# A change to a kernel

A Trainium2 kernel in Tile. Each change is traced through the code before it is run; then its result is given, and at the end why.

## The inputs

From the reference program:

~~~python
kernel_name = 'mk_perceiver_d2_seqx_r4_0c5ecc'
~~~

The reference program's inputs, by name, type and shape:

~~~text
x: float32 [16, 64, 256]
ctx_768: float32 [16, 1601, 192]
L0_xattn_wq: float32 [256, 256]
L0_xattn_bq: float32 [256]
L0_xattn_wk: float32 [192, 256]
L0_xattn_bk: float32 [256]
L0_xattn_wv: float32 [192, 256]
L0_xattn_bv: float32 [256]
L0_xattn_wo: float32 [256, 256]
L0_xattn_bo: float32 [256]
L0_attn_norm_w: float32 [256]
L0_attn_Wq: float32 [256, 1024]
L0_attn_Wkv: float32 [256, 1024]
L0_attn_Wout: float32 [512, 256]
L0_attn_q_gamma: float32 [16, 64]
L0_attn_k_gamma: float32 [8, 64]
L0_ffn_w1: float32 [256, 1024]
L0_ffn_b1: float32 [1024]
L0_ffn_w2: float32 [1024, 256]
L0_ffn_b2: float32 [256]
L1_xattn_Wq: float32 [256, 512]
L1_xattn_Wk: float32 [192, 512]
L1_xattn_Wv: float32 [192, 512]
L1_xattn_Wo: float32 [512, 256]
L1_xattn_bo: float32 [256]
L1_attn_t_k: float32 [256, 256]
L1_attn_t_v: float32 [256, 256]
L1_attn_t_q: float32 [256, 256]
L1_attn_W1: float32 [64, 256]
L1_attn_b1: float32 [64]
L1_attn_W2: float32 [256, 64]
L1_attn_b2: float32 [256]
L1_ffn_ln_gamma: float32 [256]
L1_ffn_ln_beta: float32 [256]
L1_ffn_router_w: float32 [8, 256]
L1_ffn_gate_up_w: float32 [8, 1536, 256]
L1_ffn_down_w: float32 [8, 256, 768]
L1_ffn_shared_gate_up_w: float32 [512, 256]
L1_ffn_shared_down_w: float32 [256, 256]
~~~

## The kernel

This version passes the check below. Parts that the changes do not touch are left out, as marked.

~~~python
import math
from contextlib import ExitStack
import concourse.bass as bass
import concourse.tile as tile
from concourse import mybir
from concourse._compat import with_exitstack
from concourse.bass_utils import run_bass_kernel_spmd
from concourse.masks import make_identity
F32 = mybir.dt.float32
I32 = mybir.dt.int32
BF16 = mybir.dt.bfloat16
AF = mybir.ActivationFunctionType
ALU = mybir.AluOpType
AX = mybir.AxisListType
PSUM = bass.MemoryType.PSUM
P = 128
B, N, D = 16, 64, 256
NT = B * N // P
S, DC = 1601, 192
DH = DC // 2
NCH = (S + P - 1) // P
SA = 801
SP = NCH * P
HALF = 7 * P
SCORES = [(0, 448), (896, 1249), (448, 896), (1249, 1601)]
PARTS = [(0, 401), (400, 801), (801, 1201), (1201, 1601)]
CHUNKS = [(0, 4), (4, 7), (7, 10), (10, 13)]
NE, FE, FS = 8, 768, 256
# ... lines 29 to 35 stand in the diff
F32_MAX = 3.4028234663852886e38
C_BQ, C_BK, C_BV, C_NORM, C_B1, C_GAMMA, C_BETA, C_GQ, C_GK, C_END = 0, 2, 4, 6, 8, 16, 18, 20, 28, 32
ERF_P = [
    -2.72614225801306e-10,
    2.77068142495902e-08,
    -2.10102402082508e-06,
    -5.69250639462346e-05,
    -7.34990630326855e-04,
    -2.95459980854025e-03,
    -1.60960333262415e-02,
]
# ... lines 47 to 55 left out
class Perceiver:
    def __init__(self, tc, ctx, a, out):
        self.tc, self.nc, self.a, self.out = tc, tc.nc, a, out
        self.pool = ctx.enter_context(tc.tile_pool(name="resident", bufs=1))
        self.small = ctx.enter_context(tc.tile_pool(name="small", bufs=4))
        self.turn = 0
    def evacuate(self, out, in_):
        self.turn += 1
        if self.turn % 2:
# ... lines 65 to 67 left out
    def load(self, pool, shape, src, tag):
        t = pool.tile(shape, F32, tag=tag, name=tag)
        self.nc.sync.dma_start(t, src)
        return t
    def token_tiles(self):
        return [self.pool.tile([P, D], F32, tag=f"xn{t}", name=f"xn{t}") for t in range(NT)]
# ... lines 74 to 80 left out
    def add_row(self, t, row):
        self.nc.gpsimd.tensor_tensor(self.x[t], self.x[t], self.rows[:, row, :], ALU.add)
# ... lines 83 to 86 left out
    def start(self):
        nc, a, pool = self.nc, self.a, self.pool
        self.x = [pool.tile([P, D], F32, tag=f"x{t}", name=f"x{t}") for t in range(NT)]
        self.load_x(0)
        self.wq = self.load(pool, [P, 2, D], a["x0_wq"].rearrange("(k p) n -> p k n", p=P), "wa")
        self.cols = self.load(pool, [P, C_END], a["cols"], "cols")
        self.wk = self.load(pool, [P, 2, D], a["x0_wk"].rearrange("(k p) n -> p k n", p=P), "wb")
# ... lines 94 to 97 left out
    def start_later(self):
        nc, a, pool = self.nc, self.a, self.pool
        self.wv = self.load(pool, [P, 2, D], a["x0_wv"].rearrange("(k p) n -> p k n", p=P), "wc")
        for t in range(1, NT):
            self.load_x(t)
        self.rows = pool.tile([P, 3, D], F32, tag="rows", name="rows")
        nc.gpsimd.dma_start(
            self.rows.rearrange("p r d -> p (r d)"), a["rows"].partition_broadcast(P)
        )
        self.wo = self.load(pool, [P, 2, D], a["x0_wo"].rearrange("(k p) n -> p k n", p=P), "wd")
    def cross0(self, later, make):
        nc, tc, a = self.nc, self.tc, self.a
        units = 2 * B
        with ExitStack() as ctx:
            sb = ctx.enter_context(tc.tile_pool(name="c0", bufs=2))
            one = ctx.enter_context(tc.tile_pool(name="c0q", bufs=1))
            ps_s = ctx.enter_context(tc.tile_pool(name="c0s", bufs=1, space=PSUM))
            ps_p = ctx.enter_context(tc.tile_pool(name="c0p", bufs=2, space=PSUM))
            pi = one.tile([P, 1], I32, tag="pi", name="pi")
# ... lines 117 to 126 left out
            parts = [one.tile([P, 4, 32], BF16, tag=f"m{i}", name=f"m{i}") for i in range(2)]
            for t in parts:
# ... lines 129 to 135 left out
            mv = one.tile([P, NT, 2], F32, tag="mv", name="mv")
            rs = one.tile([P, NT], F32, tag="rs", name="rs")
            q = [one.tile([P, B, P], F32, tag=f"q{c}", name=f"q{c}") for c in range(2)]
            xns, xts = {}, {}
            def moments(t0, t1):
# ... lines 141 to 144 left out
                var = self.small.tile([P, NT], F32, tag="var", name="var", bufs=2)[:, t0:t1]
                nc.vector.tensor_scalar(var, mv[:, t0:t1, 1], LN_EPS, None, ALU.add)
                self.inverse_root(rs[:, t0:t1], var)
            def norm(t):
                xns[t] = sb.tile([P, D], F32, tag="xn", name="xn", bufs=1)
                nc.vector.tensor_scalar(
                    xns[t], self.x[t], mv[:, t, 0:1], rs[:, t : t + 1], ALU.subtract, ALU.mult
                )
            def by_width(t):
# ... lines 154 to 156 left out
                xts[t] = sb.tile([P, 2, P], F32, tag="xt", name="xt", bufs=1)
# ... lines 158 to 175 left out
            def load(b):
                main = sb.tile([P, SP], F32, tag="ctm0", name="ctm0")
                rest = sb.tile([P, HALF], F32, tag="ctr0", name="ctr0")
                nc.sync.dma_start(main, a["ctx_m"][b])
                nc.sync.dma_start(rest, a["ctx_h"][b])
                cts[b] = main, rest
            def rest_at(row):
                return slice(0, 64) if row < HALF else slice(64, 128), row % HALF
            def keys(u, n):
                (main, rest), c = cts[u // 2], slice(u % 2 * P, (u % 2 + 1) * P)
                parts = SCORES[2 * n : 2 * n + 2]
                made = [ps_p.tile([P, 512], F32, tag="tr", name="kv") for _ in parts]
                for ps, (lo, hi) in zip(made, parts):
# ... lines 189 to 191 left out
                for ps, (lo, hi) in zip(made, parts):
                    r, at = rest_at(lo)
                    nc.tensor.matmul(
                        ps[:, : hi - lo],
                        self.wk[r, 1, c],
                        rest[r, at : at + hi - lo],
# ... lines 198 to 200 left out
                for ps, (lo, hi) in zip(made, parts):
# ... lines 202 to 207 left out
            def values(u, n):
                (main, rest), c = cts[u // 2], slice(u % 2 * P, (u % 2 + 1) * P)
                groups = CHUNKS[n], CHUNKS[n + 2]
                made = [ps_p.tile([P, 4, P], F32, tag="tr", name="kv") for _ in groups]
                for ps, (lo, hi) in zip(made, groups):
# ... lines 213 to 221 left out
                for i in range(4):
                    for ps, (lo, hi) in zip(made, groups):
                        if lo + i < hi:
                            r, at = rest_at((lo + i) * P)
                            nc.tensor.matmul(
                                ps[:, i, :],
                                rest[r, at : at + P],
# ... lines 229 to 233 left out
                for ps, (lo, hi) in zip(made, groups):
# ... lines 235 to 238 left out
            def scores(u, pp, n, later):
# ... lines 240 to 253 left out
                nc.vector.tensor_reduce(
                    mxs[u, pp][:, :, n : n + 1], s[:, :, : hi - lo], AX.X, ALU.max
                )
            def maxima(u, pp):
                nm = self.small.tile([P, 2], F32, tag="nm", name="nm")
                nc.vector.tensor_reduce(nm, mxs.pop((u, pp)), AX.X, ALU.max, negate=True)
                to = parts[pp][:, 2 * pp : 2 * pp + 2, :]
                rest = self.small.tile([P, 2], F32, tag="rest", name="rest")
                nc.gpsimd.tensor_copy(to[:, :, 0], nm)
                nc.gpsimd.tensor_tensor(rest, nm, to[:, :, 0], ALU.subtract)
                nc.gpsimd.tensor_copy(to[:, :, 1], rest)
                nc.gpsimd.tensor_tensor(to[:, :, 2], rest, to[:, :, 1], ALU.subtract)
            def maxima_by_row(u, pp):
                if u not in mts:
                    mts[u] = sb.tile([P, P], BF16, tag="mt", name="mt", bufs=3)
                r = slice(64 * pp, 64 * pp + 64)
                ps = ps_s.tile([P, P], BF16, tag="x", name="x")
                nc.tensor.transpose(ps, parts[pp].rearrange("p j r -> p (j r)"), ident16)
                nc.vector.tensor_copy(mts[u][r, :], ps[r, :])
            def weights_fill(u, pp, n):
                lo, hi = CHUNKS[n]
                w = ps_s.tile([P, 2, 4, P], F32, tag="w", name="w")
                rows = [slice(32 * j, 32 * j + 32) for j in (2 * pp, 2 * pp + 1)]
                for k in range(lo, hi):
                    for i, r in enumerate(rows):
# ... lines 279 to 286 left out
                for i, r in enumerate(rows):
                    r = slice(r.start, r.start + 3)
                    nc.tensor.matmul(
                        w[:, i, : hi - lo, :],
                        ones16[r, :],
                        mts[u][r, :].unsqueeze(1).to_broadcast([3, hi - lo, P]),
# ... lines 293 to 297 left out
            def weights_exp(u, pp, n, w):
                lo, hi = CHUNKS[n]
                if (u, n) not in pts:
                    pts[u, n] = sb.tile([P, 4, 4, P], F32, tag="pt", name="pt", bufs=3)
# ... lines 302 to 324 left out
            def finish(u):
                b, c = u // 2, u % 2
                ps = ps_s.tile([P, 4, 32], F32, tag="x", name="x")
                nc.tensor.transpose(ps.rearrange("p j d -> p (j d)"), sums.pop(u), self.ident)
                den = self.small.tile([P, 4], F32, tag="den", name="den")
                nc.vector.reciprocal(den, ps[:, :, 16])
                to = att[b // 2][N * (b % 2) : N * (b % 2) + N, c * P : (c + 1) * P]
                to = to.rearrange("p (j e d) -> p j e d", j=4, e=2)
                for e in range(2):
                    r = slice(N * e, N * e + N)
                    nc.vector.tensor_tensor(
                        to[:, :, e, :],
                        ps[r, :, :16],
                        den[r, :].unsqueeze(2).to_broadcast([N, 4, 16]),
                        ALU.mult,
                    )
            def kv(name):
                return ps_p.tile([P, 512], F32, tag="tr", name=name)
            def due(t, first, period=1):
                u, m = divmod(t - first, 8)
                return (u, m) if 0 <= u < units and m % period == 0 else None
            with tc.manual_schedule():
                load(0)
# ... lines 348 to 353 left out
                load(1)
                for t in range(-4, 8 * units + 13):
                    made = []
                    def fill(t=t, made=made):
                        if d := due(t, 10):
                            u, m = d
                            made.append((u, (m + 1) % 2, m // 2))
                            made.append(weights_fill(*made[0]))
# ... lines 362 to 365 left out
                    if made:
                        weights_exp(*made[0], made[1])
# ... lines 368 to 376 left out
                    if (d := due(t, 20)) and d[1] == 0:
                        finish(d[0])
# ... lines 379 to 385 left out
                    if t == 4:
                        moments(1, NT)
                        self.add_row(0, 0)
                    n, m = divmod(t + 8, 32)
                    if 1 <= n < NT:
# ... lines 391 to 397 left out
                    if t % 16 == 4 and 20 <= t < 16 * B - 12:
                        load(t // 16 + 1)
# ... lines 400 to 412 left out
    def cross0_sums(self, t, pool, psum):
        m = psum("at")
# ... lines 415 to 418 left out
        self.ats[t] = pool.tile([P, 2, P], F32, tag="at0", name="at0", bufs=1)
# ... lines 420 to 428 left out
    def load_self(self, pool):
        nc, a = self.nc, self.a
        self.sq = self.load(pool, [P, 2, 1024], a["s_wq"].rearrange("(k p) n -> p k n", p=P), "sq")
        self.skv = self.load(
            pool, [P, 2, 1024], a["s_wkv"].rearrange("(k p) n -> p k n", p=P), "skv"
        )
        self.so = self.load(pool, [P, 4, D], a["s_wo"].rearrange("(k p) n -> p k n", p=P), "so")
# ... lines 436 to 442 left out
    def load_early(self, pool):
        nc, a = self.nc, self.a
        self.early = pool
        self.f1 = self.load(pool, [P, 2, 1024], a["f_w1"].rearrange("(k p) n -> p k n", p=P), "ut")
        self.f2 = self.load(pool, [P, 8, D], a["f_w2"].rearrange("(k p) n -> p k n", p=P), "ut")
        self.cns = [
            pool.tile([P, NCH, DC + 1], F32, tag=f"cn{i}", name=f"cn{i}", bufs=1) for i in range(2)
# ... lines 450 to 453 left out
    def load_context(self, b):
# ... lines 455 to 460 left out
        full = (NCH - 1) * P
        nc.sync.dma_start(
            self.cns[b % 2][:, : NCH - 1, :DC],
            a["ctx"][b, :full, :].rearrange("(k p) d -> p k d", p=P),
        )
        nc.sync.dma_start(self.cns[b % 2][: S - full, NCH - 1, :DC], a["ctx"][b, full:, :])
    def norm(self, pool, tag, t, scale, bias):
        mv = self.moments(t)
        var = self.small.tile([P, 1], F32, tag="var1", name="var1")
        self.nc.vector.tensor_scalar(var, mv[:, 1:2], scale, bias, ALU.mult, ALU.add)
# ... lines 471 to 479 left out
    def middle(self, make):
        nc, tc = self.nc, self.tc
        H = 8
        with ExitStack() as ctx:
            sb = ctx.enter_context(tc.tile_pool(name="sa", bufs=2, reuse_waits="tile"))
            one = ctx.enter_context(tc.tile_pool(name="sa1", bufs=1, reuse_waits="tile"))
            ps_q = ctx.enter_context(tc.tile_pool(name="saq", bufs=3, space=PSUM, reuse_waits="tile"))
            ps_y = ctx.enter_context(tc.tile_pool(name="say", bufs=1, space=PSUM, reuse_waits="tile"))
            ps_m = ctx.enter_context(tc.tile_pool(name="sam", bufs=4, space=PSUM, reuse_waits="tile"))
            mask = one.tile([P, N], F32, tag="mask", name="mask")
            nc.gpsimd.memset(mask, 1.0)
            for b in range(2):
                r = slice(b * N, b * N + N)
                nc.gpsimd.affine_select(
# ... lines 494 to 496 left out
                    compare_op=ALU.is_ge,
# ... lines 498 to 507 left out
            nc.vector.tensor_tensor(
                by_pair, by_pair, gk.unsqueeze(2).to_broadcast([P, 4, 2]), ALU.mult
            )
            def psum(name):
                return ps_m.tile([P, 512], F32, tag="m", name=name)
# ... lines 513 to 520 left out
            def turn_keys(t):
# ... lines 522 to 528 left out
                kts[t] = sb.tile([P, 4, P], F32, tag="kt", name="kt", bufs=1)
                nc.scalar.copy(kts[t], m.rearrange("p (m n) -> p m n", m=4))
            def turn_queries(t, n):
                if n == 0:
                    qts[t] = sb.tile([P, 8, P], F32, tag="qt", name="qt", bufs=1)
# ... lines 534 to 540 left out
                nc.vector.tensor_tensor(
                    qts[t][:, 4 * n : 4 * n + 4, :],
                    m.rearrange("p (m n) -> p m n", m=4),
                    gam[:, 4 * n : 4 * n + 4].unsqueeze(2).to_broadcast([P, 4, P]),
                    ALU.mult,
                )
            def scores(t):
# ... lines 548 to 561 left out
                p = ps[t] = sb.tile([P, 2, 4, 2 * N], F32, tag="p", name="p", bufs=1)
                for e in range(2):
                    nc.scalar.activation(p[:, e], ss[e], AF.Tanh, scale=1.0 / 50.0)
                    nc.scalar.activation(p[:, e], p[:, e], AF.Exp, scale=50.0 / 8.0)
                    of = p[:, e].rearrange("p m (g i) -> p (m g) i", g=2)
                    nc.vector.tensor_tensor(
                        of, of, mask.unsqueeze(1).to_broadcast([P, 8, N]), ALU.mult
                    )
            def attend(t):
                made = [psum(f"o{i}") for i in range(4)]
                p, v = ps.pop(t), self.vs[t % 2]
                for h in (*range(0, H, 2), *range(1, H, 2)):
                    for b in range(2):
                        r, at = slice(b * N, b * N + N), h % 4 * 65
                        nc.tensor.matmul(
                            made[2 * (h // 4) + b][:, at : at + 65],
# ... lines 578 to 582 left out
                o = os[t] = sb.tile([P, 2, H, 64], F32, tag="o", name="o", bufs=1)
                for i, m in enumerate(made):
# ... lines 585 to 587 left out
                    nc.vector.tensor_tensor(
                        o[:, i % 2, i // 2 * 4 : i // 2 * 4 + 4, :],
                        m[:, :, :64],
                        den.unsqueeze(2).to_broadcast([P, 4, 64]),
                        ALU.mult,
                    )
            def join(t):
# ... lines 595 to 605 left out
                ats[t] = sb.tile([P, 4, P], F32, tag="at", name="at", bufs=1)
                nc.scalar.copy(ats[t], m.rearrange("p m b n -> p m (b n)"))
            def attention_out(t):
                m = psum("y")[:, :D]
                at = ats.pop(t)
                self.accumulate(m, [(at[:, k, :], self.so[:, k, :]) for k in range(4)])
# ... lines 612 to 624 left out
            last = NT - 1
            def each(*pieces):
                for f, t, *more in pieces:
                    if 0 <= t < NT and (f, t) not in ((feed.norm2, last), (feed.norm3, last - 1)):
                        f(t, *more)
            with tc.manual_schedule():
                for t in range(NT):
                    before, after = t - 1, t + 1
                    first = last if t == 0 else NT
                    end = t if t == last else NT
                    each(
                        (turn_keys, t),
                        (turn_queries, t, 0),
                        (last_of_cross0, first, 0),
                        (feed.turn2, before),
                        (turn_queries, t, 1),
                        (last_of_cross0, first, 1),
                        (feed.norm3, before - 1),
                        (make.norm1, after if t else NT),
                        (feed.hidden, before, 0),
                        (feed.hidden, before, 1),
# ... lines 646 to 669 left out
    def load_cross1(self):
        a, pool = self.a, self.pool
        self.yq = self.load(pool, [P, 2, 512], a["x1_wq"].rearrange("(k p) n -> p k n", p=P), "wa")
        self.yk = self.load(pool, [P, 4, D], a["x1_wkt"].rearrange("(k p) n -> p k n", p=P), "wb")
        self.yv = self.load(
            pool, [DH, 2, 512], a["x1_wv"].rearrange("(k p) n -> p k n", p=DH), "wc"
        )
        self.yo = self.load(pool, [P, 4, D], a["x1_wo"].rearrange("(k p) n -> p k n", p=P), "wd")
# ... lines 678 to 711 left out
    def cross1(self, ps_m, scan, early):
        nc, tc, a = self.nc, self.tc, self.a
        units = 4 * B
        with ExitStack() as ctx:
            sb = ctx.enter_context(tc.tile_pool(name="c1", bufs=2, reuse_waits="tile"))
            ps_s = ctx.enter_context(tc.tile_pool(name="c1s", bufs=2, space=PSUM, reuse_waits="tile"))
            ps_w = ctx.enter_context(tc.tile_pool(name="c1w", bufs=2, space=PSUM, reuse_waits="tile"))
            cts, cns, qws = self.cts, self.cns, self.qws
            ss, ps, pts, us, uts, ats = ({} for _ in range(6))
            def turned(name):
                return ps_m.tile([P, 512], F32, tag="tr", name=name)
            feed = FeedForward(
                self,
                sb,
                turned,
                lambda: ps_m.tile([P, D], F32, tag="tr", name="y"),
                ("at", "at", "pt", "p"),
# ... lines 729 to 742 left out
            def scores_rest(v):
                for n, (lo, hi) in enumerate(PARTS):
                    r = slice((n % 2) * 64, (n % 2) * 64 + 64)
                    at = 0 if n < 2 else 401
                    nc.tensor.matmul(
                        ss[v][n // 2][:, n % 2, : hi - lo],
                        queries_of(v, 1)[r, :],
                        cts[v // 4][1][r, at : at + hi - lo],
# ... lines 751 to 753 left out
            def weights(v):
                s0, s1 = ss.pop(v)
                mx = self.small.tile([P, 2], F32, tag="mx", name="mx")
                nc.vector.tensor_reduce(mx[:, 0:1], s0[:, :, :401], AX.XY, ALU.max)
                nc.vector.tensor_reduce(mx[:, 1:2], s1[:, :, :400], AX.XY, ALU.max)
                nm = self.small.tile([P, 1], F32, tag="nm", name="nm")
                nc.vector.tensor_reduce(nm, mx, AX.X, ALU.max, negate=True)
# ... lines 761 to 778 left out
            def weigh(v):
                pt, cn = pts.pop(v), cns[v // 4 % 2]
                u = ps_w.tile([P, DC + 1], F32, tag="w", name="u")
                for k in range(NCH):
                    if k == 7:
                        scan.go_on()
# ... lines 785 to 804 left out
            def values(t):
# ... lines 806 to 817 left out
                ats[t] = sb.tile([P, 4, P], F32, tag="at", name="at")
                self.evacuate(ats[t], m)
            def output(t):
                m = ps_m.tile([P, D], F32, tag="tr", name="m")
                self.accumulate(m, [(ats[t][:, k, :], self.yo[:, k, :]) for k in range(4)])
                nc.vector.tensor_tensor(self.x[t], m, self.x[t], ALU.add)
                scan.ready = t + 1
            def place(long=False):
                if next(feed, False) is False:
                    scan.go_on(long=long)
            with tc.manual_schedule():
                next(feed)
                for v in range(units + 2):
# ... lines 831 to 835 left out
                    if v - 2 == units - 1:
                        values(NT - 1)
                        output(NT - 1)
# ... lines 839 to 845 left out
                    if t < NT and m == 0:
                        self.queries(t, turned)
                    if t < NT and 1 <= m < 5:
                        self.queries_by_width(t, 2 * (m - 1), turned)
# ... lines 850 to 852 left out
                    if t < NT and 1 <= m < 5:
                        self.queries_by_width(t, 2 * (m - 1) + 1, turned)
                    t, m = divmod(v - 9, 8)
                    if 0 <= t < NT - 1 and m == 0:
                        values(t)
                    if 0 <= t < NT - 1 and m == 1:
                        output(t)
# ... lines 860 to 867 left out
    def load_steps(self, pool):
# ... lines 869 to 872 left out
        self.tq = self.load(pool, [P, 2, D], a["t_qt"].rearrange("(k p) n -> p k n", p=P), "tq")
        self.w1t = self.load(pool, [P, 2, N], a["t_w1t"].rearrange("(k p) n -> p k n", p=P), "t_w1t")
        self.w2t = self.load(pool, [N + 1, D], a["t_w2t"], "t_w2t")
        self.w2 = self.load(pool, [P, 2, N], a["t_w2"].rearrange("(k p) n -> p k n", p=P), "t_w2")
        self.b1 = pool.tile([P, N], F32, tag="t_b1", name="t_b1")
        self.nc.gpsimd.dma_start(self.b1, a["t_b1"].partition_broadcast(P))
        self.nc.vector.tensor_tensor(
            self.tkr[:, :, D:], self.tkr[:, :, :D], self.tkr[:, :, D:], ALU.subtract
        )
    def steps(self, one, sb, ps_m):
        nc = self.nc
        rate = -0.001 * 2.0 / (N * D)
        ones = one.tile([P, P], F32, tag="ones", name="ones")
        nc.gpsimd.memset(ones, 1.0)
# ... lines 887 to 893 left out
        def psum(name):
            return ps_m.tile([P, 512], F32, tag="tr", name=name)
        for t in range(NT):
            yield t + 1, False
# ... lines 898 to 902 left out
            yield t + 1, False
# ... lines 904 to 908 left out
            yield t + 1, False
# ... lines 910 to 913 left out
            yield t + 1, False
# ... lines 915 to 924 left out
            yield t + 1, False
# ... lines 926 to 934 left out
            for i in range(2):
                r = slice(i * N, (i + 1) * N)
                yield t + 1, True
# ... lines 938 to 943 left out
                nc.scalar.activation(pdf[r], pdf[r], AF.Exp, scale=-0.5)
# ... lines 945 to 951 left out
                yield t + 1, False
# ... lines 953 to 956 left out
                yield t + 1, False
# ... lines 958 to 973 left out
                yield t + 1, False
# ... lines 975 to 978 left out
                yield t + 1, False
# ... lines 980 to 989 left out
                nc.tensor.matmul(mb[:, :N], ones[r, :], da[r], start=True, stop=True)
# ... lines 991 to 1017 left out
                new = sb.tile([N + 1, D], F32, tag="w2t", name="w2t", bufs=4)
# ... lines 1019 to 1023 left out
                yield t + 1, False
# ... lines 1025 to 1027 left out
            yield t + 1, True
# ... lines 1029 to 1031 left out
            yield t + 1, False
# ... lines 1033 to 1036 left out
            yield t + 1, False
# ... lines 1038 to 1042 left out
            self.stepped = t + 1
    def inputs(self, one, sb, ps_m, router, rows):
        nc = self.nc
        xt = self.xt
        before = one.tile([P, P], F32, tag="before", name="before")
        nc.gpsimd.memset(before, 1.0)
        nc.gpsimd.affine_select(
            before, before, [[1, P]], ALU.is_gt, 0.0, base=0, channel_multiplier=-1
        )
        number = self.counted(one, "number", [[0, 1]], 1)
        first = self.counted(one, "first", [[CAP, NE]], 0)
# ... lines 1054 to 1059 stand in the diff
            return ps_m.tile([P, 512], F32, tag="tr", name=name)
        for t in range(NT):
            yield t + 1, False
            mv = self.moments(t)
            var = self.small.tile([P, 1], F32, tag="var1", name="var1")
            nc.vector.tensor_scalar(
                var, mv[:, 1:2], 1.0 + LN_EPS, LN_EPS * LN_EPS, ALU.mult, ALU.add
            )
            row = [sb.tile([P, XW], F32, tag=f"row{i}", name=f"row{i}") for i in range(2)]
            self.normalized([row[0][:, :D]], t, mv, var)
            nc.gpsimd.tensor_copy(row[1][:, :D], row[0][:, :D])
            for i in range(2):
                nc.gpsimd.tensor_scalar(row[i][:, D : D + 1], number, t * P, None, ALU.add)
            yield t + 1, False
# ... lines 1074 to 1080 left out
            self.turned = t + 1
            yield t + 1, True
            m = psum("lg")
            self.accumulate(
                m[:, :NE], [(xt[t // 4][:, k, tok], router[:, k, :]) for k in range(2)]
            )
            hots, both = self.gates(sb, m[:, :NE], [i[:, D + 1 :] for i in row])
            yield t + 1, False
            m = psum("rank")
            self.accumulate(m[:, :NE], [(before, both), (ones, self.taken)])
            at = sb.tile([P, NE], F32, tag="at", name="at")
            nc.vector.tensor_tensor(at, m[:, :NE], first, ALU.add)
            pos = sb.tile([P, 2], F32, tag="pos", name="pos")
            for i in range(2):
                nc.vector.tensor_tensor(hots[i], hots[i], at, ALU.mult)
            for i in range(2):
                nc.vector.tensor_reduce(pos[:, i : i + 1], hots[i], AX.X, ALU.add)
            for i in range(2):
                to = sb.tile([P, 1], I32, tag=f"to{i}", name=f"to{i}")
                nc.vector.tensor_copy(to, pos[:, i : i + 1])
                nc.gpsimd.indirect_dma_start(
# ... lines 1102 to 1112 stand in the diff
        mv = self.small.tile([P, 2], F32, tag="mv1", name="mv1")
        self.nc.vector.bn_aggr(mv, st)
        return mv
    def normalized(self, to, t, mv, var):
        rs = self.small.tile([P, 1], F32, tag="rs1", name="rs1")
        self.inverse_root(rs, var)
        for xs in to:
            self.nc.vector.tensor_scalar(xs, self.x[t], mv[:, 0:1], rs, ALU.subtract, ALU.mult)
    def counted(self, pool, name, pattern, by, base=0):
        shape = [P] + [n for _, n in pattern]
        i = pool.tile(shape, I32, tag=f"{name}i", name=f"{name}i")
        self.nc.gpsimd.iota(i, pattern, base=base, channel_multiplier=by)
        f = pool.tile(shape, F32, tag=name, name=name)
        self.nc.vector.tensor_copy(f, i)
        return f
# ... lines 1128 to 1153 left out
        nc.vector.scalar_tensor_tensor(p, p, 0.5, q, ALU.mult, ALU.mult)
        nc.vector.tensor_scalar(p, p, 0.5, None, ALU.add)
        return p
    def mark_rows(self, one, rows):
        nc = self.nc
        none = one.tile([P, XW], F32, tag="none", name="none")
        nc.gpsimd.memset(none, 0.0)
        number = self.counted(one, "none_n", [[0, 1]], 1, B * N)
        nc.vector.tensor_copy(none[:, D : D + 1], number)
        n = SPARE // P + 1
# ... lines 1164 to 1212 stand in the diff
            sb = ctx.enter_context(tc.tile_pool(name="mo", bufs=2))
            weights = ctx.enter_context(tc.tile_pool(name="wm", bufs=4))
            one = ctx.enter_context(tc.tile_pool(name="mo1", bufs=1))
            ps_g = ctx.enter_context(tc.tile_pool(name="mog", bufs=4, space=PSUM))
            ps_y = ctx.enter_context(tc.tile_pool(name="moy", bufs=2, space=PSUM))
            ps_m = self.ps_m
            ws, xs, xst, hids = {}, {}, {}, {}
            def shared_part(t0, t1):
                n = (t1 - t0) * P
                tok = slice(t0 % 4 * P, t0 % 4 * P + n)
                gu = shared[:, : 4 * FS].rearrange("p (k n) -> p k n", k=2)
                dn = shared[:, 4 * FS :].rearrange("p (k n) -> p k n", n=D)
                hid = sb.tile([P, 2, 512], F32, tag="hids", name="hids")[:, :, :n]
                for i in range(2):
                    parts = []
                    for lo in (i * P, FS + i * P):
                        ps = ps_g.tile([P, 512], F32, tag="g", name="g")[:, :n]
                        self.accumulate(
                            ps,
                            [(gu[:, k, lo : lo + P], xt[t0 // 4][:, k, tok]) for k in range(2)],
                        )
# ... lines 1234 to 1241 stand in the diff
                    self.accumulate(y, [(hid[:, k, at], dn[:, k, :]) for k in range(2)])
                    nc.vector.tensor_tensor(self.x[t], y, self.x[t], ALU.add)
                    nc.sync.dma_start(self.out[t * P : (t + 1) * P, :], self.x[t])
                    scan.beside()
            def load_weights(j, e):
                ws[j] = weights.tile([P, WE], F32, tag="w", name="w")
                nc.sync.dma_start(ws[j], e)
            def load_rows(j, src):
                xs[j] = sb.tile([P, XW], F32, tag="xs", name="xs", bufs=4)
                nc.sync.dma_start(xs[j], src)
            def turn(j):
                m = ps_m.tile([P, 512], F32, tag="tr", name="xst")
                for c in range(2):
                    nc.tensor.transpose(
                        m[:, c * P : (c + 1) * P], xs[j][:, c * P : (c + 1) * P], self.ident
                    )
                xst[j] = sb.tile([P, 2, P], F32, tag="xst", name="xst")
                self.scaled(xst[j], m)
            def hidden(j):
                gu = ws[j][:, : 4 * FE].rearrange("p (k n) -> p k n", k=2)
                hids[j] = sb.tile([P, 6, P], F32, tag="hid", name="hid")
                for i in range(3):
                    ps = ps_g.tile([P, 4, P], F32, tag="g", name="g")
                    for n in range(4):
                        lo = (n // 2) * FE + (2 * i + n % 2) * P
                        self.accumulate(
                            ps[:, n, :],
# ... lines 1269 to 1276 stand in the diff
                self.accumulate(ps, [(hids[j][:, k, :], dn[:, k, :]) for k in range(6)])
                y = sb.tile([P, D], F32, tag="ys", name="ys")
                nc.vector.tensor_scalar(y, ps, xs[j][:, D + 1 :], None, ALU.mult)
                to = sb.tile([P, 1], I32, tag="to", name="to")
                nc.vector.tensor_copy(to, xs[j][:, D : D + 1])
# ... lines 1282 to 1318 stand in the diff
        def wide(name):
            return sb.tile([P, NE], F32, tag=name, name=name)
        def narrow(name):
            return sb.tile([P, 1], F32, tag=name, name=name)
        def largest(i, of):
            top, first, hot = narrow(f"top{i}"), narrow(f"first{i}"), wide(f"hot{i}")
            nc.vector.tensor_reduce(top, of, AX.X, ALU.max)
            nc.vector.scalar_tensor_tensor(hot, of, top, num, ALU.is_equal, ALU.mult)
            nc.vector.tensor_reduce(first, hot, AX.X, ALU.min)
            nc.vector.tensor_scalar(hot, num, first, None, ALU.is_equal)
# ... lines 1329 to 1336 left out
        both = wide("both")
        nc.vector.tensor_tensor(both, hot1, hot2, ALU.add)
        nc.vector.tensor_reduce(den, probs, AX.X, ALU.add)
# ... lines 1340 to 1346 left out
        return (hot1, hot2), both
class Projections:
    def __init__(self, net, pool):
        self.net, self.nc, self.pool = net, net.nc, pool
        self.x1, self.xts, self.made, self.ssqs, self.qks = ({} for _ in range(5))
# ... lines 1352 to 1356 left out
    def project(self, t, n, psum, keep=True):
        nc, net = self.nc, self.net
# ... lines 1359 to 1367 left out
        if t not in self.ssqs:
            self.ssqs[t] = net.small.tile([P, 24], F32, tag="ssq", name="ssq", bufs=2)
            self.qks[t] = self.pool.tile([P, 3, 8, 64], F32, tag="qk", name="qk")
        if keep:
            self.made[t, n] = m
        else:
            self.made[t, n] = self.qks[t][:, n]
            nc.vector.tensor_copy(self.qks[t][:, n], m)
        nc.vector.tensor_reduce(self.ssqs[t][:, 8 * n : 8 * n + 8], sq, AX.X, ALU.add)
# ... lines 1377 to 1381 left out
    def over_norm(self, t, n):
        self.nc.vector.tensor_tensor(
            self.qks[t][:, n],
            self.made.pop((t, n)),
            self.ssqs[t][:, 8 * n : 8 * n + 8].unsqueeze(2).to_broadcast([P, 8, 64]),
            ALU.mult,
        )
class FeedForward:
    def __init__(self, net, pool, psum, psum_y, tags=("xs2", "xt2", "hid", "xs3")):
        self.net, self.nc, self.pool, self.psum, self.psum_y = net, net.nc, pool, psum, psum_y
        self.tags = tags
        self.x2, self.xts, self.hids, self.ys, self.x3 = ({} for _ in range(5))
# ... lines 1394 to 1399 left out
    def hidden(self, t, n):
        nc, net = self.nc, self.net
        if n == 0:
            self.hids[t] = self.pool.tile([P, 8, P], F32, tag=self.tags[2], name="hid")
        m = self.psum("h").rearrange("p (f n) -> p f n", f=4)
        for i in range(4):
            f = 4 * n + i
            net.accumulate(
                m[:, i, :],
                [(net.f1[:, k, f * P : (f + 1) * P], self.xts[t][:, k, :]) for k in range(2)],
            )
        for i in range(4):
            f = 4 * n + i
            nc.scalar.activation(
                self.hids[t][:, f, :],
                m[:, i, :],
                AF.Gelu,
                bias=net.cols[:, C_B1 + f : C_B1 + f + 1],
            )
    def out(self, t, n):
        if n == 0:
            self.ys[t] = self.psum_y()
        for f in range(4 * n, 4 * n + 4):
            self.nc.tensor.matmul(
                self.ys[t],
                self.hids[t][:, f, :],
# ... lines 1426 to 1438 left out
    def rest(self):
        t = NT - 1
        self.norm2(t)
        self.norm3(t - 1)
        yield
        self.turn3(t - 1)
        self.turn2(t)
        yield
        self.hidden(t, 0)
        yield
        self.hidden(t, 1)
        yield
# ... lines 1451 to 1453 left out
        yield
        self.turn3(t)
class Beside:
    def __init__(self, net, steps, inputs):
        self.net, self.ready = net, 0
        net.stepped = net.turned = 0
        self.lists = [steps, inputs]
        self.needs = [next(i) for i in self.lists]
        self.skip = [0, 0]
    def go_on(self, long=False, behind=2):
        there = self.ready, self.net.stepped
        free = [
            n
            for n in range(2)
            if not self.skip[n]
            and self.needs[n]
            and self.needs[n][0] <= there[n]
            and (long or not self.needs[n][1])
        ]
        self.skip = [max(n - 1, 0) for n in self.skip]
        if free:
            n = min(free, key=lambda n: (not self.needs[n][1], n))
            self.skip[n] = behind if self.needs[n][1] else 0
# ... lines 1477 to 1484 stand in the diff
            self.beside()
@with_exitstack
def perceiver_kernel(ctx: ExitStack, tc: tile.TileContext, a: dict, out: bass.AP):
    net = Perceiver(tc, ctx, a, out)
    net.start()
    dram = ctx.enter_context(tc.tile_pool(name="rows", bufs=1, space=bass.MemoryType.DRAM))
    rows = dram.tile([SPARE + P, XW], F32, tag="rows", name="rows")
    with tc.tile_pool(name="w0", bufs=1) as weights, tc.tile_pool(name="w1", bufs=2) as pool:
        make = Projections(net, pool)
        net.cross0(lambda: net.load_self(weights), make)
        early = ctx.enter_context(ExitStack())
        net.load_early(early.enter_context(tc.tile_pool(name="early", bufs=2, side="right")))
        net.load_cross1()
        net.xt = net.transposed_tiles()
        net.middle(make)
    one = ctx.enter_context(tc.tile_pool(name="st1", bufs=1))
    sb = ctx.enter_context(tc.tile_pool(name="st", bufs=2))
    ps_m = ctx.enter_context(tc.tile_pool(name="tr", bufs=2, space=PSUM, reuse_waits="tile"))
    net.load_steps(one)
    router = net.load(one, [P, 2, 8], a["m_rw"].rearrange("(k p) n -> p k n", p=P), "rw")
    net.ps_m = ps_m
    shared = net.load(one, [P, 6 * FS], a["m_sw"], "sw")
    scan = Beside(net, net.steps(one, sb, ps_m), net.inputs(one, sb, ps_m, router, rows))
    net.cross1(ps_m, scan, lambda: net.mark_rows(one, rows))
    early.close()
    net.experts(shared, rows, scan)
def layout(i):
# ... lines 1512 to 1514 left out
    def expert(gu, dn):
        parts = [
            w.transpose(0, 2, 1).reshape(len(w), -1, P, w.shape[1]).transpose(0, 2, 1, 3)
            for w in (gu, dn)
        ]
        return np.concatenate([w.reshape(len(w), P, -1) for w in parts], axis=2)
# ... lines 1521 to 1539 left out
    arrays = {
# ... lines 1541 to 1546 left out
        "rows": np.concatenate([i["L0_xattn_bo"], i["L0_ffn_b2"], i["L1_xattn_bo"]]),
# ... lines 1548 to 1568 left out
        "m_w": expert(i["L1_ffn_gate_up_w"], i["L1_ffn_down_w"]),
# ... lines 1570 to 1572 left out
def kernel(**inputs):
# ... lines 1574 to 1577 left out
    a = {
        k: nc.dram_tensor(f"in_{k}", v.shape, mybir.dt.from_np(v.dtype), kind="ExternalInput").ap()
# ... lines 1580 to 1586 left out
~~~

## The check

Each version is built for the chip and then run in the instruction-level simulator with its race detector on. The run must end, and the outputs must be finite and agree with the reference within bounds. A version can fail by a data race, a semaphore race, a deadlock, NaN or inf, wrong values, a read of memory that it has not written, or a refusal by the build. The simulator fills memory that was never written with NaN and refuses most reads of bytes that still belong to an earlier tile. Tile gives a tile its slot at its first write; tiles of one tag take their slots in the order in which the code first writes them, while other ready work may be reordered; a deadlock over slots is found when the kernel is built.

## Change 1, to the kernel above

~~~diff
--- before.py
+++ after.py
@@ -29,7 +29,8 @@
 WE = 2 * 2 * FE + FE // P * D
 CAP = B * N
 SPARE = NE * CAP
-BLOCKS = 15
+FULL, BEGUN, LATE = 7, 7, 9
+BLOCKS = FULL + BEGUN + LATE
 XW = D + 2
 LN_EPS = 1e-5
 RMS_EPS = 2.0**-23
@@ -1054,6 +1055,7 @@
         ones = one.tile([P, P], F32, tag="ones1", name="ones1")
         nc.gpsimd.memset(ones, 1.0)
         self.num = self.counted(one, "num", [[1, NE]], 0, -NE)
+        self.count = None
         self.taken = one.tile([P, NE], F32, tag="taken", name="taken")
         nc.gpsimd.memset(self.taken, 0.0)
         def psum(name):
@@ -1102,11 +1104,12 @@
                     rows, bass.IndirectOffsetOnAxis(to, 0), row[i], None
                 )
             nc.vector.tensor_tensor(self.taken, self.taken, both, ALU.add)
-        yield NT, False
-        m = psum("count")
-        nc.tensor.matmul(m[:, :NE], ones, self.taken, start=True, stop=True)
-        self.count = one.tile([P, NE], F32, tag="count", name="count")
-        nc.vector.tensor_copy(self.count, m[:, :NE])
+            if t >= NT - 2:
+                yield t + 1, False
+                m = psum("count")
+                nc.tensor.matmul(m[:, :NE], ones, self.taken, start=True, stop=True)
+                self.count = one.tile([P, NE], F32, tag=f"count{t}", name="count")
+                nc.vector.tensor_copy(self.count, m[:, :NE])
     def moments(self, t):
         st = self.small.tile([P, 6], F32, tag="st", name="st")
         self.nc.vector.bn_stats(st, self.x[t])
@@ -1164,49 +1167,90 @@
         nc.sync.dma_start(
             rows.rearrange("(n p) d -> p n d", p=P), none.unsqueeze(1).to_broadcast([P, n, XW])
         )
-    def blocks(self, one):
+    def begun(self, one, count, full=False):
+        shape = [P, NE, NE]
+        steps = self.counted(one, "steps", [[P, NE]], 0, P if full else 0)
+        more = one.tile(shape, F32, tag="more", name="more")
+        self.nc.vector.tensor_tensor(
+            more,
+            count.unsqueeze(2).to_broadcast(shape),
+            steps.unsqueeze(1).to_broadcast(shape),
+            ALU.is_ge if full else ALU.is_gt,
+        )
+        n = one.tile([P, NE], F32, tag="begun", name="begun", bufs=3)
+        self.nc.vector.tensor_reduce(n, more, AX.X, ALU.add)
+        return n
+    def blocks(self, one, name, n, there, first=None):
         nc = self.nc
-        def tile_of(name, shape, dtype=F32):
-            return one.tile(shape, dtype, tag=name, name=name)
-        shape = [P, NE, NE - 1]
-        steps = self.counted(one, "steps", [[P, NE - 1]], 0, P)
-        more = tile_of("more", shape)
-        nc.vector.tensor_tensor(
-            more,
-            self.count.unsqueeze(2).to_broadcast(shape),
-            steps.unsqueeze(1).to_broadcast(shape),
-            ALU.is_gt,
-        )
-        extra = tile_of("extra", [P, NE])
-        nc.vector.tensor_reduce(extra, more, AX.X, ALU.add)
-        ends = extra
+        def tile_of(tag, shape, dtype=F32, **more):
+            return one.tile(shape, dtype, tag=tag, name=tag, **more)
+        ends = there
         for d in (1, 2, 4):
             new = tile_of(f"ends{d}", [P, NE])
             nc.vector.tensor_copy(new[:, :d], ends[:, :d])
             nc.vector.tensor_tensor(new[:, d:], ends[:, d:], ends[:, :-d], ALU.add)
             ends = new
-        shape = [P, BLOCKS, NE]
-        block = self.counted(one, "block", [[1, BLOCKS]], 0)
-        done = tile_of("done", shape)
+        yield
+        shape = [P, n, NE]
+        block = self.counted(one, f"block{n}", [[1, n]], 0)
+        done = tile_of(f"done{n}", shape)
         nc.vector.tensor_tensor(
             done,
             ends.unsqueeze(1).to_broadcast(shape),
             block.unsqueeze(2).to_broadcast(shape),
             ALU.is_le,
         )
-        e, at = tile_of("blocke", [P, BLOCKS]), tile_of("blockat", [P, BLOCKS])
+        e, at = tile_of("blocke", [P, n]), tile_of("blockat", [P, n])
         nc.vector.tensor_reduce(e, done, AX.X, ALU.add)
-        nc.vector.tensor_tensor(
-            done, done, extra.unsqueeze(1).to_broadcast(shape), ALU.mult
-        )
+        back = there
+        if first is not None:
+            back = tile_of("back", [P, NE])
+            nc.vector.tensor_tensor(back, there, first, ALU.add)
+            nc.vector.tensor_tensor(back[:, :-1], back[:, :-1], first[:, 1:], ALU.subtract)
+        nc.vector.tensor_tensor(done, done, back.unsqueeze(1).to_broadcast(shape), ALU.mult)
         nc.vector.tensor_reduce(at, done, AX.X, ALU.add)
+        yield
         nc.vector.tensor_tensor(at, block, at, ALU.subtract)
-        nc.vector.tensor_scalar(at, at, 1.0, float(P), ALU.add, ALU.mult)
+        if first is not None:
+            nc.vector.tensor_scalar(at, at, first[:, 0:1], None, ALU.add)
+        nc.vector.tensor_scalar(at, at, float(P), None, ALU.mult)
         nc.vector.scalar_tensor_tensor(at, e, float(CAP), at, ALU.mult, ALU.add)
-        both = tile_of("blocks", [P, 2, BLOCKS], I32)
+        both = tile_of(name, [P, 2, n], I32)
         nc.vector.tensor_scalar(both[:, 0, :], at, float(SPARE), None, ALU.min)
         nc.vector.tensor_scalar(both[:, 1, :], e, float(NE - 1), None, ALU.min)
-        return both
+        taken = tile_of(f"taken{name}", [P, NE])
+        nc.vector.tensor_tensor(taken, there, ends, ALU.subtract)
+        nc.vector.scalar_tensor_tensor(taken, taken, float(n), there, ALU.add, ALU.min)
+        nc.vector.tensor_scalar(taken, taken, 0.0, None, ALU.max)
+        yield both, taken
+    def first_blocks(self, one):
+        nc, count0 = self.nc, self.count
+        there = self.begun(one, count0, full=True)
+        for made in self.blocks(one, "full", FULL, there):
+            pass
+        full, taken = made
+        yield full
+        there = self.begun(one, count0)
+        nc.vector.tensor_tensor(there, there, taken, ALU.subtract)
+        yield
+        for made in self.blocks(one, "more", BEGUN, there, taken):
+            yield
+        begun, more = made
+        self.worked = one.tile([P, NE], F32, tag="worked", name="worked")
+        nc.vector.tensor_tensor(self.worked, taken, more, ALU.add)
+        yield begun
+    def last_blocks(self, one):
+        there = self.begun(one, self.count)
+        self.nc.vector.tensor_tensor(there, there, self.worked, ALU.subtract)
+        yield
+        for made in self.blocks(one, "late", LATE, there, self.worked):
+            yield
+        yield made[0]
+    def gated(self, out, gate, up, sg):
+        nc = self.nc
+        nc.scalar.activation(sg, gate, AF.Tanh, scale=0.5)
+        nc.vector.scalar_tensor_tensor(sg, sg, 1.0, gate, ALU.add, ALU.mult)
+        nc.vector.scalar_tensor_tensor(out, sg, 0.5, up, ALU.mult, ALU.mult)
     def experts(self, shared, rows, scan):
         nc, tc, xt, a = self.nc, self.tc, self.xt, self.a
         with ExitStack() as ctx:
@@ -1234,8 +1278,7 @@
                         parts.append(ps)
                         scan.beside()
                     sg = sb.tile([P, 512], F32, tag="sgs", name="sgs")[:, :n]
-                    nc.scalar.activation(sg, parts[0], AF.Silu)
-                    nc.vector.tensor_tensor(hid[:, i, :], parts[1], sg, ALU.mult)
+                    self.gated(hid[:, i, :], parts[0], parts[1], sg)
                 for t in range(t0, t1):
                     y = ps_y.tile([P, D], F32, tag="y", name="y")
                     at = slice((t - t0) * P, (t - t0 + 1) * P)
@@ -1269,8 +1312,8 @@
                             [(gu[:, k, lo : lo + P], xst[j][:, k, :]) for k in range(2)],
                         )
                     sg = sb.tile([P, 2, P], F32, tag="sg", name="sg")
-                    nc.scalar.activation(sg, ps[:, :2, :], AF.Silu)
-                    nc.vector.tensor_tensor(hids[j][:, 2 * i : 2 * i + 2, :], ps[:, 2:, :], sg, ALU.mult)
+                    self.gated(hids[j][:, 2 * i : 2 * i + 2, :], ps[:, :2, :], ps[:, 2:, :], sg)
+                    scan.beside()
             def output(j):
                 dn = ws[j][:, 4 * FE :].rearrange("p (k n) -> p k n", n=D)
                 ps = ps_y.tile([P, D], F32, tag="y", name="y")
@@ -1282,37 +1325,67 @@
                 nc.gpsimd.indirect_dma_start(
                     self.out, bass.IndirectOffsetOnAxis(to, 0), y, None, compute_op=ALU.add
                 )
-            def load(j, table):
-                if j < NE:
-                    load_weights(j, a["m_w"][j])
-                    load_rows(j, rows[j * CAP : j * CAP + P, :])
-                elif j < NE + BLOCKS:
-                    n = j - NE
-                    at = nc.sync.value_load(table[0:1, 0, n : n + 1], min_val=0, max_val=SPARE)
-                    e = nc.sync.value_load(table[0:1, 1, n : n + 1], min_val=0, max_val=NE - 1)
-                    load_weights(j, a["m_w"][bass.ds(e, 1)].rearrange("o p n -> (o p) n"))
-                    load_rows(j, rows[bass.ds(at, P), :])
+            tables, starts = {}, {}
+            def read(j):
+                table, n = tables["full"], j
+                for name, size in (("full", FULL), ("begun", BEGUN), ("late", LATE)):
+                    if n < size:
+                        table = tables[name]
+                        break
+                    n -= size
+                starts[j] = nc.sync.value_load(table[0:1, 0, n : n + 1], min_val=0, max_val=SPARE)
+                e = nc.sync.value_load(table[0:1, 1, n : n + 1], min_val=0, max_val=NE - 1)
+                load_weights(j, a["m_w"][bass.ds(e, 1)].rearrange("o p n -> (o p) n"))
+            def load(j):
+                load_rows(j, rows[bass.ds(starts[j], P), :])
             with tc.manual_schedule():
+                shared_part(0, 4)
+                shared_part(4, 6)
+                scan.counted()
+                parts = self.first_blocks(one)
+                tables["full"] = next(parts)
                 for j in range(4):
-                    load_weights(j, a["m_w"][j])
-                shared_part(0, 4)
-                scan.turn(7)
-                shared_part(4, 7)
-                scan.finish()
-                for j in range(4):
-                    load_rows(j, rows[j * CAP : j * CAP + P, :])
-                shared_part(7, 8)
+                    read(j)
+                    load(j)
+                shared_part(6, 7)
                 turn(0)
-                for j in range(NE + BLOCKS):
+                for j in range(FULL):
                     hidden(j)
-                    if j == 0:
-                        table = self.blocks(one)
-                    if j + 1 < NE + BLOCKS:
+                    if j + 1 < FULL:
                         turn(j + 1)
+                    scan.beside()
                     if j:
                         output(j - 1)
-                        load(j + 3, table)
-                output(NE + BLOCKS - 1)
+                        scan.beside()
+                    made = next(parts, None)
+                    if made is not None:
+                        tables["begun"] = made
+                    if j and j + 3 < BLOCKS:
+                        read(j + 3)
+                        if j + 3 < FULL:
+                            load(j + 3)
+                scan.finish()
+                for j in range(FULL, FULL + 3):
+                    load(j)
+                output(FULL - 1)
+                read(FULL + 3)
+                load(FULL + 3)
+                shared_part(7, 8)
+                turn(FULL)
+                parts = self.last_blocks(one)
+                for j in range(FULL, BLOCKS):
+                    hidden(j)
+                    made = next(parts, None)
+                    if made is not None:
+                        tables["late"] = made
+                    if j + 1 < BLOCKS:
+                        turn(j + 1)
+                    if j > FULL:
+                        output(j - 1)
+                        if j + 3 < BLOCKS:
+                            read(j + 3)
+                            load(j + 3)
+                output(BLOCKS - 1)
     def gates(self, sb, logits, to):
         nc = self.nc
         num = self.num
@@ -1477,8 +1550,8 @@
             self.needs[n] = next(self.lists[n], None)
     def beside(self):
         self.go_on(long=True, behind=1)
-    def turn(self, tiles):
-        while self.net.turned < tiles:
+    def counted(self):
+        while self.net.count is None:
             self.beside()
     def finish(self):
         while any(self.needs):
~~~

### Trace

1. The hunks in order.
- `BLOCKS` becomes 7+7+9=23. It was 8 fixed blocks plus 15, also 23.
- `inputs` sets `self.count = None` and makes the count inside the token loop for t=6 and t=7, under tags `count6` and `count7`.
- `blocks` becomes a generator. `begun`, `first_blocks`, `last_blocks` and `gated` are new. All index tiles are in pool `one` (`st1`, bufs=1) unless a `bufs` is given.
- Both Silu sites become Tanh plus two VectorE instructions, and `hidden` gains `scan.beside()`.
- `load` splits into `read` (value loads and weights, tag `w`, 4 slots) and `load` (rows, tag `xs`, 4 slots).
- The expert schedule splits at `FULL`, with `shared_part(7, 8)` moved behind block 6.
- `Beside.turn` is replaced by `Beside.counted`.

2. Is `self.count` defined before `while self.net.count is None`? `Beside.__init__` advances both generators once, and `inputs` sets None before its first yield. At t=6 the added part gives the tile of 7 token tiles. `Beside.counted` and `Perceiver.counted` are on different classes, so no name is hidden. `count6` and `count7` are distinct tags, so `count0` stays valid after t=7.

3. Removing `scan.turn(7)` leaves `shared_part(4, 6)` reading `xt[1]` columns 0..255, which need `turned` at 6. `shared_part(0, 4)` calls `beside` 4 times in its gate/up part, and the old position of `scan.beside()` in the per-tile loop gives 4 more. How far the lists are when `cross1` ends depends on left-out `place` calls. The printed lines do not settle this and no fault is claimed.

4. `gated`: tanh(g/2)+1, times g, times 0.5, times up equals silu(g)·up. Each `scalar_tensor_tensor` has one PSUM tensor input (`gate`, then `up`) and `sg` in SBUF. The PSUM limit of one tensor input for VectorE holds. `sg` and `out` are in place or distinct with equal shapes.

5. Block arithmetic. Example: `there`=[2,0,1,...], first=None. Ends are [2,2,3,...]. For block 2, `done`=[1,1,0,...], e=2, at=2-2=0, giving row 2·CAP. With `first`, the sum over done experts of there+first[e]-first[e+1] telescopes to the ends plus first[0]-first[e]. Then `block - at + first[0]` yields local index + first[e]. That is right. When all 8 are done, e=8 and at reaches 8·CAP or more, clamped to SPARE. The `back` slice updates in place elementwise with equal slices, which is sound.

6. `taken`: there-ends is minus the start of the expert's run; plus n, min with there, max with 0 gives the number of blocks served. The three stages therefore partition each expert's blocks. FULL blocks use `is_ge` with steps starting at 128, so only rows of tiles 0..6 are in them.

7. Slots for weights and rows. Reads and loads 0..3 fill 4 slots. At j=1 `output(0)` precedes `read(4)`. At j=6 `output(5)` precedes `read(9)`. After the loop, `load(7..9)` take the slots of 3, 4, 5, all finished, and `output(6)` precedes `read(10)` and `load(10)`. No cycle over `w` or `xs` here.

8. When do the tables arrive? In the first loop, j=0 resumes `first_blocks` up to its plain yield. j=1, 2, 3 take the three yields inside `blocks`. j=4 yields `begun`, before `read(7)` in the same trip. In the second loop, j=7 takes the yield after `there`, j=8, 9, 10 take those of `blocks`, j=11 delivers `late`, and `read(14)` follows. Each name is set in time.

9. Tags in `one`, across the calls. `ends1/2/4`, `blocke`, `blockat`, `done7`, `block7` and `back` are consumed within a call. `begun` has 3 bufs and each is finished before the fourth would come. `full`, `late`, `takenfull`, `takenmore`, `takenlate`, `worked` are separate. The second stage calls `self.blocks(one, "more", BEGUN, there, taken)`, which makes `both = tile_of(name, [P, 2, n], I32)`, hence tag `more`. `begun` also makes `more = one.tile(shape, F32, tag="more", name="more")` in the same pool. Both share one slot.

10. Does that overlap in life? Uses of the slot: `begun` for full (finished), `begun` at j=0 (finished by its reduce), the I32 table at j=4, then `begun` from `last_blocks` at j=7. The table serves blocks 7..13. `read(7)`, `read(8)`, `read(9)` come at j=4, 5, 6, and `read(10)` before the second loop. `read(11)`, `read(12)`, `read(13)` come at j=8, 9, 10, all after j=7. So the F32 `more` is first written while three reads of the table are still ahead.

11. What follows: the table's release depends on all its accessors, including the `value_load` pairs for 11..13. The VectorE compare at j=7 needs that release. `read(11)` itself follows `output(7)`, and `read(12)` follows the weights DMA of block 11 on the sync queue, which needs the `w` slot of block 7. That slot frees only after `output(7)`, and the hidden block 8 and turn work are coded behind the compare. Under `manual_schedule` VectorE runs in code order, so `y` of `output(7)` on VectorE stands behind the compare. The compare waits for `read(13)`, which waits for that work: a cycle. A different size or dtype does not matter, since tag slots are sized to the largest.

12. Could it surface as a stale read instead? Only if the slot were handed over with readers outstanding. The release waits for every accessor, so the allocation cannot be satisfied, and the build's check finds this before simulation.

13. Remaining: `out` is now written directly for tile 7 after scatter-adds of full blocks. The rows are disjoint, and tile-7 contributions only come from `output(7)` on, behind `shared_part(7, 8)`. Tile orders conflicting same-tensor accesses. No earlier fault.

14. Weighing: step 3 is open but at most a simulator-time fault. The `more` tag collision is certain on every schedule and is met at build time, so a deadlock over the slot is expected.

Verdict before the run: it deadlocks (chance of passing: 4 in 100).

### Result

The version deadlocked.

~~~text
DeadlockException: Deadlock detected!
Tile w_20275 (needed by I-20276, InstDMACopy from kernel.py::1291) is waiting for a slot of tag 'w' (without tag= or offset=, a tile's tag is its name) of pool 'wm' (bufs=4); all of that tag's slots are held by w_19903, w_19983, w_20057, w_20097.
Tile more_20177 (needed by I-20178, InstTensorTensor from kernel.py::1174) is waiting for a slot of tag 'more' (without tag= or offset=, a tile's tag is its name) of pool 'mo1' (bufs=1); all of that tag's slots are held by more_19794.
If the tiles on a line above must be live at the same time, raise bufs= for their tag or give some of them another tag.
  line 1656, in kernel: with tile.TileContext(nc) as tc:
~~~

## Trying a fix

Steps 10 and 11 found this fault: `more_20177`, the compare in `begun`, wants the one `more` slot that table `more_19794` holds, while `w_20275` waits for a `w` slot. The pool is `mo1`, not `st1`. The table needs its own tag; the scratch tile keeps its name.

~~~diff
--- before.py
+++ after.py
@@ -1234,5 +1234,5 @@
         nc.vector.tensor_tensor(there, there, taken, ALU.subtract)
         yield
-        for made in self.blocks(one, "more", BEGUN, there, taken):
+        for made in self.blocks(one, "started", BEGUN, there, taken):
             yield
         begun, more = made
~~~

The table becomes `started` and its counterpart `takenstarted`, names that no other printed tile of `mo1` uses. The compare at j=7 then waits only for earlier VectorE work, so `read(11)` to `read(13)` no longer close a cycle. The extra slot holds 14 I32 values per partition, with a small space risk. The `turned` count of step 3 remains the larger uncertainty, since its pacing rests on left-out lines. Chance of passing: 82 in 100.

The patched version passed the check.

The run confirms that a separate tag for the second table clears the build, and the patched version passes the simulated check; it was not run on a chip. The patch cures the fault for the check and gives up no overlap and no part of the change, only a little SBUF. No other printed tag needs mending.

## Why change 1 failed

Tiles of one tag share its `bufs` slots, and when all of them are held a new tile waits until every access to the tile whose slot it takes is done; the message shows that wait, and Tile's rule for releases gives what ends it. With one slot, code that must run before the old tile's last read cannot wait for that slot.

Before the change, `blocks` ran once. Its scratch was tagged `more` and its table `blocks`, so the two never met.

On a chip. The build stops while the instructions are being ordered, so no program exists and nothing reaches a chip.

The trace in hindsight. The verdict was right. Steps 9 to 11 decided it.

Step 1 is false in "All index tiles are in pool `one` (`st1`, bufs=1)": the message puts `more` in 'mo1', which `experts` opens with the name `mo1`; the count tiles go to `st1`. Step 10 is false in "the I32 table at j=4": it is written in the third part of `blocks`, at j=3, and handed over at j=4. Neither changes the cycle.

Step 3 rested on left-out lines; the patched version keeps the removal of `scan.turn(7)` and passes, which closes that doubt for the check. The pass also bears out the arithmetic of steps 5 and 6 on the inputs of the check.

To carry over. When a helper takes a tile's tag from a `name` argument, list every value passed beside the literal tags of the same pool. For each match, compare the last read of the older tile with the first write of the next, and follow what that read waits for.
